# A change to a kernel

A Trainium2 kernel in Tile for eight cores. Each change is traced through the code before it is run; then its result is given, and at the end why.

## The reference

~~~python
import numpy as np
import jax
import jax.numpy as jnp
def _softmax(x, axis=-1):
    return jax.nn.softmax(x, axis=axis)
def _gelu(x):
    return jax.nn.gelu(x, approximate=True)
def _silu(x):
    return jax.nn.silu(x)
def _sigmoid(x):
    return jax.nn.sigmoid(x)
def _layernorm(x, axis=-1, eps=1e-05):
    m = jnp.mean(x, axis=axis, keepdims=True)
    v = jnp.var(x, axis=axis, keepdims=True)
    return (x - m) / jnp.sqrt(v + eps)
def _scatter_add(tgt, idx, src, axis=0):
    return tgt.at[idx].add(src)
def _segment_sum(src, seg, n):
    return jax.ops.segment_sum(src, seg, n)
kernel_name = 'mk_cond_seq_d1_seqx_r2_bbc130'
def setup_float32(seed: int=0):
    np.random.seed(seed)
    _w = jnp.asarray
    def _rec_inputs():
        import jax
        import jax.numpy as jnp
        _rk = jax.random.key(0)
        x = -0.0002928 + 1 * jax.random.normal(jax.random.fold_in(_rk, 1), (2, 2048, 512), jnp.float32)
        _lenS = 2048 - jax.random.randint(jax.random.fold_in(_rk, 7), (2,), 0, max(1, 2048 // 4) + 1, jnp.int32)
        _lenS2 = 2048 - jax.random.randint(jax.random.fold_in(_rk, 8), (2,), 0, max(1, 2048 // 4) + 1, jnp.int32)
        cond_1024 = 0.000887014 + 1.03683 * jax.random.normal(jax.random.fold_in(_rk, 11), (2, 512), jnp.float32)
        return (x, cond_1024)
    x, cond_1024 = _rec_inputs()
    def _L0_cond_setup():
        import jax, jax.numpy as jnp
        import numpy as np
        D = 512
        H = 16
        DH = D // H
        FF = int(D * 2.0)
        EPS = 1e-06
        def _ln(t):
            mu = jnp.mean(t, axis=-1, keepdims=True)
            var = jnp.mean((t - mu) ** 2, axis=-1, keepdims=True)
            return (t - mu) * jax.lax.rsqrt(var + EPS)
        key = jax.random.key(0)
        ks = jax.random.split(key, 16)
        B, L = (2, 1024)
        s = 0.02
        return {'x': jax.random.normal(ks[0], (B, L, D), jnp.float32), 'c': jax.random.normal(ks[1], (B, 1, D), jnp.float32), 'Wq': jax.random.normal(ks[2], (D, D), jnp.float32) * s, 'bq': jnp.zeros((D,), jnp.float32), 'Wk': jax.random.normal(ks[3], (D, D), jnp.float32) * s, 'bk': jnp.zeros((D,), jnp.float32), 'Wv': jax.random.normal(ks[4], (D, D), jnp.float32) * s, 'bv': jnp.zeros((D,), jnp.float32), 'Wo': jax.random.normal(ks[5], (D, D), jnp.float32) * s, 'bo': jnp.zeros((D,), jnp.float32), 'W1': jax.random.normal(ks[6], (D, FF), jnp.float32) * s, 'b1': jnp.zeros((FF,), jnp.float32), 'W2': jax.random.normal(ks[7], (FF, D), jnp.float32) * s, 'b2': jnp.zeros((D,), jnp.float32), 'Wada': jax.random.normal(ks[8], (D, 6 * D), jnp.float32) * s, 'bada': jnp.zeros((6 * D,), jnp.float32)}
    _L0_cond_all = _L0_cond_setup()
    _L0_cond_in = {k: v for k, v in _L0_cond_all.items() if k in ('Wq', 'bq', 'Wk', 'bk', 'Wv', 'bv', 'Wo', 'bo', 'W1', 'b1', 'W2', 'b2', 'Wada', 'bada')}
    del _L0_cond_all
    return {'x': x, 'cond_1024': cond_1024, 'L0_cond_Wq': _L0_cond_in['Wq'], 'L0_cond_bq': _L0_cond_in['bq'], 'L0_cond_Wk': _L0_cond_in['Wk'], 'L0_cond_bk': _L0_cond_in['bk'], 'L0_cond_Wv': _L0_cond_in['Wv'], 'L0_cond_bv': _L0_cond_in['bv'], 'L0_cond_Wo': _L0_cond_in['Wo'], 'L0_cond_bo': _L0_cond_in['bo'], 'L0_cond_W1': _L0_cond_in['W1'], 'L0_cond_b1': _L0_cond_in['b1'], 'L0_cond_W2': _L0_cond_in['W2'], 'L0_cond_b2': _L0_cond_in['b2'], 'L0_cond_Wada': _L0_cond_in['Wada'], 'L0_cond_bada': _L0_cond_in['bada']}
def reference_float32(x, cond_1024, L0_cond_Wq, L0_cond_bq, L0_cond_Wk, L0_cond_bk, L0_cond_Wv, L0_cond_bv, L0_cond_Wo, L0_cond_bo, L0_cond_W1, L0_cond_b1, L0_cond_W2, L0_cond_b2, L0_cond_Wada, L0_cond_bada):
    import jax
    import jax.numpy as jnp
    def _L0_cond_ref(x, c, Wq, bq, Wk, bk, Wv, bv, Wo, bo, W1, b1, W2, b2, Wada, bada):
        import jax, jax.numpy as jnp
        import numpy as np
        D = 512
        H = 16
        DH = D // H
        FF = int(D * 2.0)
        EPS = 1e-06
        def _ln(t):
            mu = jnp.mean(t, axis=-1, keepdims=True)
            var = jnp.mean((t - mu) ** 2, axis=-1, keepdims=True)
            return (t - mu) * jax.lax.rsqrt(var + EPS)
        B, L, _ = x.shape
        ada = jax.nn.silu(c) @ Wada + bada
        shift_msa, scale_msa, gate_msa, shift_mlp, scale_mlp, gate_mlp = jnp.split(ada, 6, axis=-1)
        h = _ln(x) * (1.0 + scale_msa) + shift_msa
        q = (h @ Wq + bq).reshape(B, L, H, DH)
        k = (h @ Wk + bk).reshape(B, L, H, DH)
        v = (h @ Wv + bv).reshape(B, L, H, DH)
        scale = 1.0 / np.sqrt(DH).astype(np.float32)
        scores = jnp.einsum('blhe,bshe->bhls', q, k)
        A = jax.nn.softmax(scale * scores, axis=-1)
        out = jnp.einsum('bhls,bshd->blhd', A, v)
        out = jnp.transpose(out, (0, 2, 1, 3)).reshape(B, L, H * DH)
        x = x + gate_msa * (out @ Wo + bo)
        h2 = _ln(x) * (1.0 + scale_mlp) + shift_mlp
        m = jax.nn.gelu(h2 @ W1 + b1, approximate=False) @ W2 + b2
        return x + gate_mlp * m
    x = _L0_cond_ref(x, cond_1024[:, None, :], L0_cond_Wq, L0_cond_bq, L0_cond_Wk, L0_cond_bk, L0_cond_Wv, L0_cond_bv, L0_cond_Wo, L0_cond_bo, L0_cond_W1, L0_cond_b1, L0_cond_W2, L0_cond_b2, L0_cond_Wada, L0_cond_bada)
    return x
_drawn_inputs = setup_float32
def setup_float32(seed=0):
    import zlib
    import numpy as np
    out = dict(_drawn_inputs(seed))
    spreads = {'L0_cond_bq': (0.0, 0.8),
     'L0_cond_bk': (0.0, 0.8),
     'L0_cond_bv': (0.0, 0.666),
     'L0_cond_bo': (0.0, 0.272),
     'L0_cond_b1': (0.0, 0.72),
     'L0_cond_b2': (0.0, 0.296),
     'L0_cond_bada': (0.0, 0.318)}
    factors = {'L0_cond_Wq': 8.0, 'L0_cond_Wk': 8.0, 'L0_cond_Wv': 3.212}
    for name, (base, spread) in spreads.items():
        noise = np.random.default_rng([zlib.crc32(name.encode()), seed]).standard_normal(out[name].shape)
        drawn = base * np.exp(spread * noise) if base else spread * noise
        out[name] = jnp.asarray(drawn.astype(out[name].dtype))
    for name, factor in factors.items():
        out[name] = (out[name] * factor).astype(out[name].dtype)
    return out
def setup_inputs():
    return {k: jnp.asarray(v).astype(jnp.bfloat16) for k, v in setup_float32(0).items()}
def reference(**inputs):
    out = reference_float32(**{k: v.astype(jnp.float32) for k, v in inputs.items()})
    return jax.tree.map(lambda v: v.astype(jnp.bfloat16), out)
~~~

## The kernel

This version passes the check below.

~~~python
from concourse import mybir
import concourse.bass as bass
from concourse.masks import make_identity
BF = mybir.dt.bfloat16
F32 = mybir.dt.float32
AF = mybir.ActivationFunctionType
OP = mybir.AluOpType
PE = mybir.EngineType.PE
ACT = mybir.EngineType.Activation
GROUPS = [list(range(8))]
D, L, FF = 512, 2048, 1024
EPS = 1e-6
SCALE = 32 ** -0.5
SHIFT = 400.0
SUM_MIN, SUM_MAX = 1e-28, 1e33
def input_shard_spec():
    hp = ("core_b", "hbm")
    return {
        "x": ("core_a", None, None),
        "L0_cond_Wada": (None, ("core_a", "core_b", "hbm")),
        "L0_cond_bada": (("core_a", "core_b", "hbm"),),
        "L0_cond_Wq": (None, hp),
        "L0_cond_Wk": (None, hp),
        "L0_cond_Wv": (None, hp),
        "L0_cond_bq": (hp,),
        "L0_cond_bk": (hp,),
        "L0_cond_bv": (hp,),
    }
def kernel(tc, ins, outs):
    nc = tc.nc
    x, cond = ins["x"], ins["cond_1024"]
    W = {k: ins["L0_cond_" + k] for k in
         ("Wq", "bq", "Wk", "bk", "Wv", "bv", "Wo", "bo", "W1", "b1", "W2", "b2", "Wada", "bada")}
    out = outs[0]
    pid = nc.partition_id()
    with tc.sbuf_pool(name="const", bufs=1) as cp, tc.sbuf_pool(name="work", bufs=2) as wp, \
            tc.psum_pool(name="ps", bufs=1) as ps, tc.manual_schedule():
        nc.scalar.preload_act_table_set("natural_log_exp_and_others")
        ident = cp.tile([128, 128], BF, name="ident")
        make_identity(nc, ident[:])
        bsel = nc.vector.partition_id() // 4
        xg = [cp.tile([128, 2, 2, 512], BF, name=f"xg{g}") for g in range(4)]
        rowa = cp.tile([16, 128], BF, name="rowa")
        rowb = cp.tile([16, 128], BF, name="rowb")
        wada = cp.tile([128, 4, 384], BF, name="wada")
        wqkv = cp.tile([128, 3, 4, 128], BF, name="wqkv")
        wo = cp.tile([128, 4, 512], BF, name="wo")
        w1 = cp.tile([128, 4, 1024], BF, name="w1")
        w2 = cp.tile([128, 8, 512], BF, name="w2")
        bvb = cp.tile([128, 128], BF, name="bvb")
        brow = cp.tile([128, 2, 512], BF, name="brow")
        xown = cp.tile([128, 4, 512], BF, name="xown")
        xv = x[0].rearrange("(i b m a t) d -> a b i t m d", b=2, m=2, a=2, t=2)
        def ldx(g, t, eng):
            eng.dma_start(out=xg[g][:, t], in_=xv[g // 2, g % 2, :, t])
        def row(v):
            return v.rearrange("(k p) -> k p", p=128)
        nc.scalar.dma_start(out=rowa[0:8, :], in_=cond.rearrange("b (k p) -> (b k) p", p=128))
        nc.scalar.dma_start(out=rowa[8:11, :], in_=row(W["bada"][:]))
        nc.sync.dma_start(out=wada[:], in_=W["Wada"][:, :].rearrange("(k p) d -> p k d", p=128))
        ldx(0, 0, nc.sync)
        ldx(0, 1, nc.sync)
        def ldw(i):
            return nc.sync.dma_start(out=wqkv[:, i], in_=W[("Wq", "Wk", "Wv")[i]][:, :].rearrange("(k p) d -> p k d", p=128))
        ldw(1)
        ldw(0)
        nc.scalar.dma_start(out=rowb[0:1, :], in_=row(W["bq"][:]))
        nc.scalar.dma_start(out=rowb[1:2, :], in_=row(W["bk"][:]))
        nc.scalar.dma_start(out=rowb[2:10, :], in_=row(W["b1"][:]))
        def late_loads():
            first = ldw(2)
            nc.sync.dma_start(out=bvb[:], in_=W["bv"][:].rearrange("(o d) -> o d", o=1).broadcast_to([128, 128]))
            for g in (1, 2, 3):
                for t in range(2):
                    ldx(g, t, nc.sync)
            nc.sync.dma_start(out=wo[:], in_=W["Wo"][:, :].rearrange("(k p) d -> p k d", p=128))
            nc.sync.dma_start(out=w1[:], in_=W["W1"][:, :].rearrange("(k p) d -> p k d", p=128))
            nc.sync.dma_start(out=w2[:], in_=W["W2"][:, :].rearrange("(k p) d -> p k d", p=128))
            for i, src in enumerate((W["bo"][:], W["b2"][:])):
                nc.sync.dma_start(out=brow[:, i, :], in_=src.rearrange("(o d) -> o d", o=1).broadcast_to([128, 512]))
            nc.sync.dma_start(
                out=xown[:],
                in_=x[0].rearrange("(j h p) d -> p h j d", j=4, p=128)[:, :, bass.ds(pid % 4, 1), :].rearrange("p h j d -> p h (j d)"))
            return first
        zeros = cp.tile([128, 512], BF, name="zeros")
        nc.vector.memset(zeros[:], 0.0)
        ones = cp.tile([128, 128], BF, name="ones")
        nc.vector.memset(ones[:], 1.0)
        mhalf = cp.tile([128, 4], F32, name="mhalf")
        nc.gpsimd.memset(mhalf[:], -0.5)
        QT = cp.tile([128, 4, 512], BF, name="QT")
        KT = cp.tile([128, 2048], BF, name="KT")
        VO = cp.tile([128, 16, 4, 64], BF, name="VO")
        nc.gpsimd.memset(VO[:].rearrange("p t h e -> p (t h) e")[:, :, 32:64], 1.0)
        Q2 = [cp.tile([128, 2, 512], BF, name=f"Q2_{h}") for h in range(2)]
        K2 = [cp.tile([128, 2048], BF, name=f"K2_{h}") for h in range(2)]
        nc.vector.memset(Q2[0][:], 0.0)
        nc.vector.memset(K2[0][:], 0.0)
        tail = []
        def mtile(name, shape=(128, 512), dt=F32):
            tag = "m"
            if tail:
                tail[0] += 1
                tag = "mS"[tail[0] % 2]
            return ps.tile(list(shape), dt, name=name, tag=tag, bufs=2)
        ada = cp.tile([128, 24], F32, name="ada")
        cols = cp.tile([128, 10], F32, name="cols")
        sc = cp.tile([128, 4, 2], BF, name="sc")
        ca = cp.tile([128, 11], F32, name="ca")
        every = cp.tile([128, 8, 6], F32, name="every")
        def cond1(during):
            pt = mtile("pt", dt=BF)
            nc.tensor.transpose(pt[:, 0:11], rowa[0:11, :], ident[0:11, 0:11])
            nc.vector.tensor_copy(out=ca[:], in_=pt[:, 0:11])
            sg = cp.tile([128, 8], F32, name="sg")
            nc.scalar.activation(out=sg[:], in_=ca[:, 0:8], func=AF.Exp, scale=-1.0)
            during()
            nc.vector.tensor_scalar_add(sg[:], sg[:], 1.0)
            nc.vector.reciprocal(out=sg[:], in_=sg[:])
            nc.vector.tensor_tensor(out=sc[:].rearrange("p k b -> p b k"), in0=sg[:].rearrange("p (b k) -> p b k", b=2),
                                    in1=ca[:, 0:8].rearrange("p (b k) -> p b k", b=2), op=OP.mult)
        def cond2():
            p = mtile("pa", (128, 3, 2))
            for m in range(3):
                for k in range(4):
                    nc.tensor.matmul(p[:, m, :], lhsT=wada[:, k, 128 * m:128 * m + 128], rhs=sc[:, k, :], start=(k == 0), stop=(k == 3))
            mine = cp.tile([128, 2, 3], F32, name="mine")
            made = nc.vector.tensor_tensor(out=mine[:].rearrange("p b m -> p m b"), in0=p[:],
                                           in1=ca[:, 8:11].unsqueeze(2).broadcast_to([128, 3, 2]), op=OP.add)
            with tc.collective(replica_groups=GROUPS, shared_outs=[every[:]], sems=1) as cc:
                (recv,) = cc.sems
                inc = cc.remote_dma_broadcast_einops(every[:], mine[:].rearrange("p b m -> p (b m)"), remote_sem=recv, repeat="R p f -> S p R f")
                cc.wait_inc(recv, inc, acquire=[every[:]])
            clear1()
            first = late_loads()
            tc.add_manual_dep(first.ins, made.ins.name, mybir.DependencyInfo(mybir.DependencyClass.Sync, mybir.DependencyReason.DATA),
                              reason="the bulk loads stay behind the small exchange")
        def cond3():
            pt = mtile("pt2", dt=BF)
            nc.tensor.transpose(pt[:, 0:10], rowb[0:10, :], ident[0:10, 0:10])
            nc.vector.tensor_copy(out=cols[:], in_=pt[:, 0:10])
            nc.vector.tensor_copy(out=ada[:].rearrange("p (r m) -> p r m", r=8), in_=every[:, :, bass.ds(bsel * 3, 3)])
        wqs = cp.tile([128, 3, 4, 128], BF, name="wqs")
        qkb = cp.tile([128, 2], F32, name="qkb")
        vb = cp.tile([128, 128], F32, name="vb")
        sh = cp.tile([128, 4], BF, name="sh")
        s1 = cp.tile([128, 4], F32, name="s1")
        def qkv_weights():
            nc.vector.tensor_scalar_add(s1[:], ada[:, 4:8], 1.0)
            nc.vector.tensor_copy(out=sh[:], in_=ada[:, 0:4])
            for k in range(4):
                nc.vector.tensor_scalar(out=wqs[:, 0:2, k, :], in0=wqkv[:, 0:2, k, :], scalar1=s1[:, k:k + 1], scalar2=None, op0=OP.mult)
            p = mtile("pb")
            for i in range(2):
                for k in range(4):
                    nc.tensor.matmul(p[:, i:i + 1], lhsT=wqkv[:, i, k, :], rhs=sh[:, k:k + 1], start=(k == 0), stop=(k == 3))
            nc.vector.tensor_tensor(out=qkb[:], in0=p[:, 0:2], in1=cols[:, 0:2], op=OP.add)
        def v_weights():
            for k in range(4):
                nc.vector.tensor_scalar(out=wqs[:, 2, k, :], in0=wqkv[:, 2, k, :], scalar1=s1[:, k:k + 1], scalar2=None, op0=OP.mult)
            shb = cp.tile([128, 4, 128], BF, name="shb")
            nc.vector.tensor_copy(out=shb[:], in_=sh[:].unsqueeze(2).broadcast_to([128, 4, 128]))
            p = mtile("pb2")
            for k in range(4):
                nc.tensor.matmul(p[:, 0:128], lhsT=shb[:, k, :], rhs=wqkv[:, 2, k, :], start=(k == 0), stop=(k == 3))
            nc.vector.tensor_tensor(out=vb[:], in0=p[:, 0:128], in1=bvb[:], op=OP.add)
        def rstd_act(mv, rs):
            n = rs.shape[1]
            lv = wp.tile([128, 4], F32, name="lv")
            nc.scalar.activation(out=lv[:, 0:n], in_=mv[:, :, 1], func=AF.Ln, bias=EPS)
            nc.scalar.activation(out=rs, in_=lv[:, 0:n], func=AF.Exp, scale=-0.5)
        def rstd_pool(mv, rs, R=slice(0, 128)):
            n = rs.shape[1]
            ve = wp.tile([128, 4], F32, name="ve")
            nc.vector.tensor_scalar_add(ve[R, 0:n], mv[:, :, 1], EPS)
            nc.gpsimd.tensor_tensor(out=rs, in0=ve[R, 0:n], in1=mhalf[R, 0:n], op=OP.pow)
        def neg_mean(mv, rs, nm):
            nc.vector.scalar_tensor_tensor(out=nm, in0=mv[:, :, 0], scalar=-1.0, in1=rs, op0=OP.mult, op1=OP.mult)
        xns, hTs, stat = {}, {}, {}
        def ln1_bn(g, hf, t):
            xf = xg[g][:].rearrange("p a b d -> p (a b) d")
            if t == 0:
                stat[g, hf] = [wp.tile([128, 2, 6], F32, name="st"), wp.tile([128, 2, 2], F32, name="mv"), wp.tile([128, 2], F32, name="rs")]
            nc.vector.bn_stats(out=stat[g, hf][0][:, t, :], in_=xf[:, 2 * hf + t, :])
        def ln1_rs(g, hf):
            st, mv, rs = stat[g, hf]
            for t in range(2):
                nc.vector.bn_aggr(out=mv[:, t, :], in_=st[:, t, :])
            (rstd_act if g < 2 else rstd_pool)(mv, rs[:])
        def ln1_stats(g, hf):
            for t in range(2):
                ln1_bn(g, hf, t)
            ln1_rs(g, hf)
        def ln1_xn(g, hf):
            if g not in xns:
                xns[g] = wp.tile([128, 4, 512], BF, name="xn")
            xn = xns[g]
            xf = xg[g][:].rearrange("p a b d -> p (a b) d")
            _, mv, rs = stat.pop((g, hf))
            nm = wp.tile([128, 2], F32, name="nm")
            neg_mean(mv, rs[:], nm[:])
            for t in range(2):
                o, x_ = xn[:, 2 * hf + t, :], xf[:, 2 * hf + t, :]
                if g == 0 and hf == 1:
                    nc.scalar.activation(out=o, in_=x_, func=AF.Identity, scale=rs[:, t:t + 1], bias=nm[:, t:t + 1])
                else:
                    eng = nc.gpsimd if (g > 0 and t == 1) else nc.vector
                    eng.tensor_scalar(out=o, in0=x_, scalar1=rs[:, t:t + 1], scalar2=nm[:, t:t + 1], op0=OP.mult, op1=OP.add)
        def tr1(g, t):
            if t == 0:
                hTs[g] = wp.tile([128, 4, 512], BF, name="hT", bufs=2)
            hT, xn = hTs[g], xns[g]
            p = ps.tile([128, 4, 128], BF, name="ptr0", tag="S", bufs=2) if g == 0 else mtile("ptr", (128, 4, 128), BF)
            for k in range(4):
                nc.tensor.transpose(p[:, k, :], xn[:, t, 128 * k:128 * k + 128], ident[:])
            if g < 3 or t % 2 == 1:
                nc.scalar.copy(out=hT[:, :, 128 * t:128 * t + 128], in_=p[:])
            else:
                nc.vector.tensor_copy(out=hT[:, :, 128 * t:128 * t + 128], in_=p[:])
        def proj(g):
            hT = hTs[g]
            a, b = g // 2, g % 2
            def nxt(t):
                if 0 < g < 3:
                    tr1(g + 1, t)
            p = mtile("pk")
            for k in range(4):
                nc.tensor.matmul(p[:], lhsT=wqs[:, 1, k, :], rhs=hT[:, k, :], start=(k == 0), stop=(k == 3))
            kc = slice(512 * g, 512 * g + 512)
            if g < 3:
                nc.scalar.activation(out=KT[:, kc], in_=p[:], func=AF.Identity, bias=qkb[:, 1:2])
            else:
                nc.vector.tensor_scalar(out=KT[:, kc], in0=p[:], scalar1=qkb[:, 1:2], scalar2=None, op0=OP.add)
            for j in range(2):
                nc.gpsimd.tensor_copy(out=K2[0][64 * j:64 * j + 32, kc], in_=KT[0:32, kc])
            if g == 1:
                ln1_stats(3, 0)
            yield 2048
            nxt(0)
            p = mtile("pq", (128, 2, 256))
            for k in range(4):
                nc.tensor.matmul(p[:], lhsT=wqs[:, 0, k, :], rhs=hT[:, k, :], start=(k == 0), stop=(k == 3))
            qc = slice(256 * b, 256 * b + 256)
            if g < 3:
                nc.scalar.activation(out=QT[:, 2 * a:2 * a + 2, qc], in_=p[:], func=AF.Identity, bias=qkb[:, 0:1])
            else:
                nc.vector.tensor_scalar(out=QT[:, 2 * a:2 * a + 2, qc], in0=p[:], scalar1=qkb[:, 0:1], scalar2=None, op0=OP.add)
            for j in range(2):
                nc.gpsimd.tensor_copy(out=Q2[0][64 * j:64 * j + 32, a, qc], in_=QT[0:32, 2 * a + j, qc])
            if g == 1:
                ln1_stats(3, 1)
            yield 2048
            nxt(1)
            p = mtile("pv", (128, 4, 128))
            for t in range(4):
                for k in range(4):
                    nc.tensor.matmul(p[:, t, :], lhsT=hT[:, k, 128 * t:128 * t + 128], rhs=wqs[:, 2, k, :], start=(k == 0), stop=(k == 3))
                if t == 1:
                    nxt(2)
                    yield 1024
            if g == 0:
                ln1_stats(1, 0)
                ln1_stats(1, 1)
            nc.vector.tensor_tensor(out=VO[:, 4 * g:4 * g + 4, :, 0:32], in0=p[:].rearrange("p t (h e) -> p t h e", h=4),
                                    in1=vb[:].rearrange("p (h e) -> p h e", h=4).unsqueeze(1).broadcast_to([128, 4, 4, 32]), op=OP.add)
            nxt(3)
            if g == 1:
                ln1_xn(3, 0)
                ln1_xn(3, 1)
            ready.append(g)
            if g == 3:
                replicate(1)
            yield 2048
        def clear1():
            nc.gpsimd.memset(Q2[1][:], 0.0)
            nc.gpsimd.memset(K2[1][:], 0.0)
        def replicate(h):
            for j in range(2):
                for a in range(2):
                    nc.sync.dma_start(out=Q2[h % 2][64 * j:64 * j + 32, a, :], in_=QT[32 * h:32 * h + 32, 2 * a + j, :])
                nc.sync.dma_start(out=K2[h % 2][64 * j:64 * j + 32, :], in_=KT[32 * h:32 * h + 32, :])
        b1c = cp.tile([128, 8], F32, name="b1c")
        b2r = cp.tile([128, 512], F32, name="b2r")
        xres = cp.tile([128, 4, 512], F32, name="xres")
        gm = cp.tile([128, 2, 512], BF, name="gm")
        def late():
            s2 = cp.tile([128, 4], F32, name="s2")
            sh2 = cp.tile([128, 4], BF, name="sh2")
            nc.vector.tensor_scalar_add(s2[:], ada[:, 16:20], 1.0)
            nc.vector.tensor_copy(out=sh2[:], in_=ada[:, 12:16])
            dgs = []
            for n, c0 in enumerate((8, 20)):
                dg = wp.tile([128, 4, 128], BF, name="dg", bufs=2)
                for m in range(4):
                    nc.vector.tensor_scalar(out=dg[:, m, :], in0=ident[:], scalar1=ada[:, c0 + m:c0 + m + 1], scalar2=None, op0=OP.mult)
                dgs.append(dg)
            yield "d", 2
            yield "lock"
            for n, dg in enumerate(dgs):
                p = mtile("pg")
                nc.tensor.matmul(p[:], lhsT=ones[:], rhs=dg[:].rearrange("p a b -> p (a b)"), start=True, stop=True)
                nc.vector.tensor_copy(out=gm[:, n, :], in_=p[:])
                yield 512
            for k in range(4):
                nc.vector.tensor_tensor(out=wo[:, k, :], in0=wo[:, k, :], in1=gm[:, 0, :], op=OP.mult)
            bor = cp.tile([128, 512], F32, name="bor")
            nc.gpsimd.tensor_tensor(out=bor[:], in0=brow[:, 0, :], in1=gm[:, 0, :], op=OP.mult)
            for c in range(4):
                nc.gpsimd.tensor_tensor(out=xres[:, c, :], in0=xown[:, c, :], in1=bor[:], op=OP.add)
            nc.gpsimd.tensor_tensor(out=b2r[:], in0=brow[:, 1, :], in1=gm[:, 1, :], op=OP.mult)
            for k in range(8):
                nc.gpsimd.tensor_tensor(out=w2[:, k, :], in0=w2[:, k, :], in1=gm[:, 1, :], op=OP.mult)
            p = mtile("pb1")
            for m in range(8):
                for k in range(4):
                    nc.tensor.matmul(p[:, m:m + 1], lhsT=w1[:, k, 128 * m:128 * m + 128], rhs=sh2[:, k:k + 1], start=(k == 0), stop=(k == 3))
                if m % 2:
                    yield 512
            nc.vector.tensor_tensor(out=b1c[:], in0=p[:, 0:8], in1=cols[:, 2:10], op=OP.add)
            for k in range(4):
                nc.vector.tensor_scalar(out=w1[:, k, :], in0=w1[:, k, :], scalar1=s2[:, k:k + 1], scalar2=None, op0=OP.mult)
            yield "unlock", 2
        def q_cols(h, part, j, c0, c1):
            q = Q2[h % 2][64 * j:64 * j + 64]
            if h < 3:
                return q[:, part, c0:c1]
            return q.rearrange("p a (m i) -> p a m i", m=4)[:, :, :, 64 * part:64 * part + 64]
        def s_unit(h, part, segs):
            s = ps.tile([128, 2, 512], F32, name="S", bufs=2)
            for kt, c0, c1, off in segs:
                for j in range(2):
                    for c in range(2):
                        o = s[64 * c:64 * c + 64, j, off:off + c1 - c0]
                        if h == 3:
                            o = o.rearrange("p (a m i) -> p a m i", a=2, m=4)
                        nc.tensor.matmul(o, lhsT=K2[h % 2][64 * j:64 * j + 64, 128 * kt + 64 * c:128 * kt + 64 * c + 64],
                                         rhs=q_cols(h, part, j, c0, c1), start=True, stop=True, skip_group_check=True)
            p = wp.tile([128, 2, 512], BF, name="P", bufs=8)
            nc.scalar.activation(out=p[:], in_=s[:], func=AF.Exp, scale=SCALE, bias=-SHIFT)
            return p
        acc = {}
        def av_unit(h, part, segs, p):
            if (h, part) not in acc:
                acc[h, part] = ps.tile([128, 2, 512], F32, name="acc")
                if (h, part) == (0, 0):
                    for r in range(2):
                        nc.tensor.matmul(acc[h, part][:, r, :], lhsT=zeros[:, 0:128], rhs=zeros[:], start=True, stop=False, skip_group_check=True)
            o = acc[h, part]
            for kt, c0, c1, off in segs:
                for r in range(2):
                    for j in range(2):
                        nc.tensor.matmul(o[64 * j:64 * j + 64, r, c0:c1], lhsT=VO[64 * r:64 * r + 64, kt, h, :],
                                         rhs=p[64 * r:64 * r + 64, j, off:off + c1 - c0],
                                         start=(kt == 0 and (h, part) != (0, 0)), stop=False, skip_group_check=True)
        heads = {}
        lo = cp.tile([128, 16], F32, name="lo")
        hi = cp.tile([128, 16], F32, name="hi")
        nc.gpsimd.memset(lo[:], 1.0)
        nc.gpsimd.memset(hi[:], 1.0)
        pick = cp.tile([128, 128], BF, name="pick")
        nc.gpsimd.memset(pick[:], 0.0)
        for j in range(2):
            nc.gpsimd.memset(pick[64 * j + 32:64 * j + 64, :], 1.0)
        def bad_rows(o, R):
            bad = cp.tile([128, 2, 16], BF, name="bad")
            nc.vector.tensor_scalar(out=bad[:, 0, :], in0=lo[:], scalar1=SUM_MIN, scalar2=None, op0=OP.is_lt)
            nc.vector.tensor_scalar(out=bad[:, 1, :], in0=hi[:], scalar1=SUM_MAX, scalar2=None, op0=OP.is_gt)
            p = mtile("pbad")
            nc.tensor.matmul(p[:, 0:32], lhsT=pick[:], rhs=bad[:].rearrange("p a b -> p (a b)"), start=True, stop=True)
            nc.vector.tensor_reduce(out=o, in_=p[R, 0:32], op=OP.max, axis=mybir.AxisListType.X)
        def normalize(h, part):
            o = acc.pop((h, part))
            if h not in heads:
                heads[h] = wp.tile([128, 4, 128], BF, name="A")
            A = heads[h]
            t0 = wp.tile([128, 512], F32, name="t0", bufs=1)
            t1 = wp.tile([128, 512], F32, name="t1", bufs=1)
            if (h, part) == (3, 1):
                nc.scalar.copy(out=t0[:], in_=o[:, 0, :])
            else:
                nc.vector.tensor_copy(out=t0[:], in_=o[:, 0, :])
            nc.vector.tensor_tensor(out=t1[:], in0=o[:, 1, :], in1=t0[:], op=OP.add)
            zt = wp.tile([128, 16, 32], F32, name="zt", bufs=1)
            nc.vector.transpose(zt[:].rearrange("p a b -> p (a b)"), t1[:])
            rc = wp.tile([128, 16], F32, name="rc", bufs=1)
            nc.vector.tensor_scalar(out=rc[:], in0=zt[:, :, 0], scalar1=SUM_MIN, scalar2=SUM_MAX, op0=OP.max, op1=OP.min)
            nc.vector.reciprocal(out=rc[:], in_=rc[:])
            rz = wp.tile([128, 512], F32, name="rz", bufs=1)
            nc.vector.transpose(rz[:].rearrange("p (a b) -> p a b", b=32), rc[:].unsqueeze(2).broadcast_to([128, 16, 32]))
            for j in range(2):
                ov, zv = t1[64 * j:64 * j + 32, :], rz[64 * j + 32:64 * j + 64, :]
                if h < 3:
                    q = 64 * part + 32 * j
                    nc.vector.tensor_tensor(out=A[q:q + 32].rearrange("p a b -> p (a b)"), in0=ov, in1=zv, op=OP.mult)
                else:
                    for a in range(2):
                        q = 64 * a + 32 * j
                        nc.vector.tensor_tensor(out=A[q:q + 32, :, 64 * part:64 * part + 64],
                                                in0=ov.rearrange("p (a m i) -> p a m i", a=2, m=4)[:, a],
                                                in1=zv.rearrange("p (a m i) -> p a m i", a=2, m=4)[:, a], op=OP.mult)
            nc.vector.tensor_tensor(out=lo[:], in0=lo[:], in1=zt[:, :, 0], op=OP.min)
            nc.vector.tensor_tensor(out=hi[:], in0=hi[:], in1=zt[:, :, 0], op=OP.max)
        us, xbs, ges = {}, {}, {}
        class Prod:
            def __init__(self, name):
                self.p = [mtile(f"{name}{r}") for r in range(1 if tail else 2)]
            def mm(self, rows, cols, lhsT, rhs, start, stop):
                if len(self.p) == 1:
                    nc.tensor.matmul(self.p[0][rows, cols], lhsT=lhsT, rhs=rhs, start=start, stop=stop)
                    return
                for r in range(2):
                    for c in range(rows.start, rows.stop, 64):
                        nc.tensor.matmul(self.p[r][c:c + 64, cols], lhsT=lhsT[64 * r:64 * r + 64, c - rows.start:c - rows.start + 64],
                                         rhs=rhs[64 * r:64 * r + 64], start=start, stop=stop, skip_group_check=True)
            def add(self, out, view, other):
                if len(self.p) == 2:
                    t = wp.tile([128, 512], F32, name="two")
                    nc.vector.tensor_tensor(out=view(t), in0=view(self.p[0]), in1=other, op=OP.add)
                    other = view(t)
                nc.vector.tensor_tensor(out=out, in0=view(self.p[-1]), in1=other, op=OP.add)
        def norm2(x1, R):
            st = wp.tile([128, 2, 6], F32, name="st")
            mv = wp.tile([128, 2, 2], F32, name="mv")
            rs = wp.tile([128, 2], F32, name="rs")
            nm = wp.tile([128, 2], F32, name="nm")
            nc.vector.bn_stats(out=st[R, 0, :], in_=x1[R, :])
            nc.vector.bn_aggr(out=mv[R, 0, :], in_=st[R, 0, :])
            rstd_pool(mv[R, 0:1, :], rs[R, 0:1], R)
            neg_mean(mv[R, 0:1, :], rs[R, 0:1], nm[R, 0:1])
            xn = wp.tile([128, 512], BF, name="xn2")
            nc.vector.tensor_scalar(out=xn[R, :], in0=x1[R, :], scalar1=rs[R, 0:1], scalar2=nm[R, 0:1], op0=OP.mult, op1=OP.add)
            xb = wp.tile([128, 512], F32, name="xb", bufs=4)
            nc.gpsimd.tensor_tensor(out=xb[R, :], in0=x1[R, :], in1=b2r[R, :], op=OP.add)
            return xn, xb
        def turn2(xn, R):
            n = R.stop - R.start
            q = mtile("ptr2", (128, 4, 128), BF)
            for k in range(4):
                nc.tensor.transpose(q[:, k, 0:n], xn[R, 128 * k:128 * k + 128], ident[R, R])
            h2 = wp.tile([128, 4, 128], BF, name="h2")
            nc.vector.tensor_copy(out=h2[:, :, 0:n], in_=q[:, :, 0:n])
            return h2
        def post_a(blk):
            h, r0, n = blk
            R = slice(r0, r0 + n)
            A = heads[h]
            yield "lock"
            p = Prod("po")
            for k in range(4):
                p.mm(R, slice(0, 512), A[:, k, R], wo[:, k, :], k == 0, k == 3)
                yield 4 * n
            x1 = wp.tile([128, 512], F32, name="x1", bufs=2)
            p.add(x1[R, :], lambda t: t[R, :], xres[R, h, :])
            yield "unlock", 2
            xn, xbs[blk] = norm2(x1, R)
            yield "d", 5
            yield "lock"
            yield "mark"
            h2 = turn2(xn, R)
            yield 512
            yield "d", 1
            yield "mark"
            u = us[blk] = wp.tile([128, 8, 128], F32, name="u", bufs=3)
            for hf in range(2):
                p = Prod("pu")
                for m in range(4):
                    for k in range(4):
                        f = 512 * hf + 128 * m
                        p.mm(slice(0, 128), slice(128 * m, 128 * m + n), w1[:, k, f:f + 128], h2[:, k, 0:n], k == 0, k == 3)
                        if k == 1:
                            yield 400
                    if m < 3:
                        yield 400
                def view(t):
                    return t[:, :].rearrange("p (m n) -> p m n", m=4)[:, :, 0:n]
                p.add(u[:, 4 * hf:4 * hf + 4, 0:n], view, b1c[:, 4 * hf:4 * hf + 4].unsqueeze(2).broadcast_to([128, 4, n]))
                if tail and r0 + n > 64 and h == 3:
                    gelu_half(blk, hf)
                elif hf == 0:
                    yield "d", 1
            yield "unlock", 2
        def gelu_half(blk, hf):
            n = blk[2]
            if blk not in ges:
                ges[blk] = wp.tile([128, 8, 128], BF, name="ge", bufs=3)
            nc.scalar.activation(out=ges[blk][:, 4 * hf:4 * hf + 4, 0:n], in_=us[blk][:, 4 * hf:4 * hf + 4, 0:n], func=AF.Gelu)
        def gelu(*blks):
            for blk in blks:
                for hf in range(2):
                    gelu_half(blk, hf)
            yield "d", 3
        ov = out.rearrange("b (j h p) d -> h p (b j) d", j=4, p=128)
        anybad = cp.tile([128, 1], mybir.dt.int32, name="anybad")
        def gather(R, y, w):
            G = wp.tile([128, 8, w], BF, name=f"G{w}", tag="G", bufs=2)
            with tc.collective(replica_groups=GROUPS, shared_outs=[G[R]], sems=1) as cc:
                (recv,) = cc.sems
                inc = cc.remote_dma_broadcast_einops(G[R], y, remote_sem=recv, repeat="R p f -> S p R f")
                cc.wait_inc(recv, inc, acquire=[G[R]])
            return G
        def exact():
            tail.clear()
            every_row = slice(0, 128)
            Ax = xg[0][:].rearrange("p a b (c d) -> p (a b c) d", d=128)
            for h in range(4):
                O = xg[2][:, h // 2, h % 2, :]
                H = slice(32 * h, 32 * h + 32)
                QTf = QT[:].rearrange("p a b -> p (a b)")
                with tc.For_i(0, 16, 1) as t:
                    qx = wp.tile([128, 128], BF, name="qx", bufs=1)
                    nc.vector.tensor_copy(out=qx[H, :], in_=QTf[H, bass.ds((t % 4) * 512 + (t // 4) * 128, 128)])
                    sx = [ps.tile([128, 2, 512], F32, name="S", bufs=2) for _ in range(2)]
                    top = wp.tile([128, 2], F32, name="top", bufs=1)
                    for c in range(4):
                        nc.tensor.matmul(sx[c // 2][:, c % 2, :], lhsT=qx[H, :], rhs=KT[H, 512 * c:512 * c + 512], start=True, stop=True)
                    for c in range(2):
                        nc.vector.tensor_reduce(out=top[:, c:c + 1], in_=sx[c][:], op=OP.max, axis=mybir.AxisListType.XY)
                    nb = wp.tile([128, 1], F32, name="nb", bufs=1)
                    nc.vector.tensor_tensor(out=nb[:], in0=top[:, 0:1], in1=top[:, 1:2], op=OP.max)
                    nc.vector.tensor_scalar(out=nb[:], in0=nb[:], scalar1=-SCALE, scalar2=None, op0=OP.mult)
                    acx = ps.tile([128, 2, 512], F32, name="acc")
                    for c in range(2):
                        px = wp.tile([128, 2, 512], BF, name="P", bufs=8)
                        nc.scalar.activation(out=px[:], in_=sx[c][:], func=AF.Exp, scale=SCALE, bias=nb[:])
                        for b in range(2):
                            tp = mtile("tp", (128, 4, 128), BF)
                            for k in range(4):
                                nc.tensor.transpose(tp[:, k, :], px[:, b, 128 * k:128 * k + 128], ident[:])
                            pt = wp.tile([128, 4, 128], BF, name="ptx", bufs=2)
                            nc.vector.tensor_copy(out=pt[:], in_=tp[:])
                            for k in range(4):
                                kt = 8 * c + 4 * b + k
                                nc.tensor.matmul(acx[:, 0, 0:64], lhsT=pt[:, k, :], rhs=VO[:, kt, h, :], start=(kt == 0), stop=(kt == 15))
                    rx = wp.tile([128, 1], F32, name="rx", bufs=1)
                    nc.vector.reciprocal(out=rx[:], in_=acx[:, 0, 32:33])
                    nc.vector.tensor_scalar(out=O[:, bass.ds(t * 32, 32)], in0=acx[:, 0, 0:32], scalar1=rx[:], scalar2=None, op0=OP.mult)
                tp = mtile("tp", (128, 4, 128), BF)
                for k in range(4):
                    nc.tensor.transpose(tp[:, k, :], O[:, 128 * k:128 * k + 128], ident[:])
                nc.vector.tensor_copy(out=Ax[:, 4 * h:4 * h + 4, :], in_=tp[:])
            yx = xg[1][:].rearrange("p a b d -> p (a b d)")
            with tc.For_i(0, 4, 1) as h:
                p = mtile("po")
                for k in range(4):
                    nc.tensor.matmul(p[:], lhsT=Ax[:, bass.ds(h * 4 + k, 1), :].rearrange("p a b -> p (a b)"), rhs=wo[:, k, :], start=(k == 0), stop=(k == 3))
                x1 = wp.tile([128, 512], F32, name="x1", bufs=2)
                nc.vector.tensor_tensor(out=x1[:], in0=p[:], in1=xres[:, bass.ds(h, 1), :].rearrange("p a b -> p (a b)"), op=OP.add)
                xn, xb = norm2(x1, every_row)
                h2 = turn2(xn, every_row)
                g = wp.tile([128, 8, 128], BF, name="ge", bufs=3)
                u = wp.tile([128, 8, 128], F32, name="u", bufs=3)
                for hf in range(2):
                    p = mtile("pu", (128, 4, 128))
                    for m in range(4):
                        for k in range(4):
                            f = 512 * hf + 128 * m
                            nc.tensor.matmul(p[:, m, :], lhsT=w1[:, k, f:f + 128], rhs=h2[:, k, :], start=(k == 0), stop=(k == 3))
                    nc.vector.tensor_tensor(out=u[:, 4 * hf:4 * hf + 4, :], in0=p[:],
                                            in1=b1c[:, 4 * hf:4 * hf + 4].unsqueeze(2).broadcast_to([128, 4, 128]), op=OP.add)
                    nc.scalar.activation(out=g[:, 4 * hf:4 * hf + 4, :], in_=u[:, 4 * hf:4 * hf + 4, :], func=AF.Gelu)
                p = mtile("py")
                for k in range(8):
                    nc.tensor.matmul(p[:], lhsT=g[:, k, :], rhs=w2[:, k, :], start=(k == 0), stop=(k == 7))
                nc.vector.tensor_tensor(out=yx[:, bass.ds(h * 512, 512)], in0=p[:], in1=xb[:], op=OP.add)
            for h in range(4):
                G = gather(every_row, yx[:, 512 * h:512 * h + 512], 512)
                nc.sync.dma_start(out=ov[h], in_=G[:])
        def post_b(blk):
            h, r0, n = blk
            R = slice(r0, r0 + n)
            ge, xb = ges[blk], xbs[blk]
            yield "lock"
            p = Prod("py")
            for k in range(8):
                p.mm(R, slice(0, 512), ge[:, k, 0:n], w2[:, k, :], k == 0, k == 7)
                if k < 7:
                    yield 4 * n
            yield "mark"
            last = blk == blocks[4]
            w = 514 if last else 512
            y = wp.tile([128, 514], BF, name="y")
            if last:
                nc.vector.memset(y[R, 512:514], 0.0)
                bad_rows(y[R, 512:513], R)
            p.add(y[R, 0:512], lambda t: t[R, :], xb[R, :])
            yield "unlock", 2
            G = gather(R, y[R, 0:w], w)
            nc.sync.dma_start(out=ov[h, R], in_=G[R, :, 0:512])
            if last:
                f = cp.tile([128, 1], F32, name="f")
                nc.vector.tensor_reduce(out=f[R, :], in_=G[R, :, 512], op=OP.max, axis=mybir.AxisListType.X)
                nc.vector.tensor_copy(out=anybad[R, :], in_=f[R, :])
            yield 0
        def warm(n):
            p = mtile("wm")
            for _ in range(n):
                nc.tensor.matmul(p[:], lhsT=zeros[:, 0:128], rhs=zeros[:], start=True, stop=True)
        def drain(gen):
            for _ in gen:
                pass
        def chain(*gens):
            for g in gens:
                yield from g
        def half(kp, b):
            return (0, 0, [(2 * kp, 256 * b, 256 * b + 256, 0), (2 * kp + 1, 256 * b, 256 * b + 256, 256)])
        def full(h, a, kts):
            return [(h, a, [(kt, 0, 512, 0)]) for kt in kts]
        units = [(0, half(kp, 0)) for kp in range(2)]
        units += [(1, half(kp, 0)) for kp in range(2, 4)] + [(1, half(kp, 1)) for kp in range(4)]
        units += [(2, u) for u in full(0, 0, range(8, 12))] + [(3, u) for u in full(0, 0, range(12, 16)) + full(0, 1, range(16))]
        for h in range(1, 4):
            for a in range(2):
                units += [(3, u) for u in full(h, a, range(16))]
        warm(4)
        cond1(lambda: ln1_bn(0, 0, 0))
        warm(3)
        ln1_bn(0, 0, 1)
        cond2()
        ln1_rs(0, 0)
        ln1_stats(0, 1)
        ln1_xn(0, 0)
        ln1_xn(0, 1)
        warm(8)
        for t in range(4):
            tr1(0, t)
        cond3()
        qkv_weights()
        v_weights()
        ready = []
        drain(proj(0))
        ln1_xn(1, 0)
        ln1_xn(1, 1)
        def group1():
            for t in range(4):
                tr1(1, t)
                if t < 2:
                    ln1_stats(2, t)
                yield 512
            ln1_xn(2, 0)
            ln1_xn(2, 1)
            yield from proj(1)
        LAG = 3
        pend = []
        left = {(h, a): 16 for h in range(4) for a in range(2)}
        blocks = [(0, 0, 128), (1, 0, 128), (2, 0, 128), (3, 0, 64), (3, 64, 64)]
        def retire():
            u = pend.pop(0)
            av_unit(*u)
            ha = u[0:2]
            left[ha] -= 1
            if left[ha] == 0:
                normalize(*ha)
                return ha
        fill = [[0, chain(group1(), proj(2), proj(3), late()), False]]
        credit = 0
        lock = [None, 0]
        def step(i):
            for st in fill[:3]:
                if st[0] > i or (st[2] and (lock[0] or lock[1] > i)):
                    continue
                if st[2]:
                    lock[0], st[2] = st, False
                r = next(st[1], None)
                if r is None:
                    fill.remove(st)
                elif r == "lock":
                    if lock[0] is not st:
                        st[2] = True
                elif r == "mark":
                    pass
                elif isinstance(r, tuple):
                    if r[0] == "unlock":
                        lock[:] = [None, i + r[1]]
                    else:
                        st[0] = i + r[1]
                else:
                    return r
                return 0
        def run(*gens):
            for g in gens:
                for _ in g:
                    pass
        last_a = post_a(blocks[3])
        def until(gen, mark=True):
            for r in gen:
                if mark and r == "mark":
                    return
        def after(i, ha):
            h, part = ha
            if part == 1 and h < 3:
                if h < 2:
                    replicate(h + 2)
                fill.append([i + 5, post_a(blocks[h]), False])
                if h == 1:
                    fill[-1][1] = chain(fill[-1][1], iter([("d", 3)]), gelu(blocks[0], blocks[1]), post_b(blocks[0]))
                if h == 2:
                    fill.append([i + 6, post_b(blocks[1]), False])
            if ha == (3, 0):
                fill.insert(0, [i + 5, last_a, False])
        for i, (need, u) in enumerate(units):
            while need not in ready:
                step(i)
            pend.append((*u, s_unit(*u)))
            for _ in range(2):
                if len(pend) > (LAG if pend[0][0:2] in acc else LAG + 2):
                    ha = retire()
                    if ha is not None:
                        after(i, ha)
            credit = min(credit + (1500 if i < 24 else 500), 1600 if i < 24 else 510)
            while credit > 0:
                r = step(i)
                if r is None:
                    break
                credit -= r
        k = len(units)
        others = [st for st in fill if st[1] is not last_a]
        while pend:
            if len(pend) > 1:
                for _ in range(2):
                    for st in others:
                        next(st[1], None)
            retire()
        tail.append(0)
        for st in others:
            run(st[1])
        run(gelu(blocks[2]))
        for st in fill:
            if st[1] is last_a:
                run(last_a)
        run(gelu(blocks[3]))
        b2_, b3_, b4_ = (post_b(blocks[n]) for n in (2, 3, 4))
        a4 = post_a(blocks[4])
        run(b2_)
        until(a4)
        until(b3_)
        until(a4)
        run(b3_)
        run(a4, b4_)
        with tc.If(nc.values_load(anybad[64:65, 0:1]) > 0):
            exact()
~~~

## The check

Each version is built for the chip and then run in the instruction-level simulator with its race detector on. The run must end, and the outputs must be finite and agree with the reference within bounds. A version can fail by a data race, a semaphore race, a deadlock, NaN or inf, wrong values, a read of memory that it has not written, or a refusal by the build. The simulator fills memory that was never written with NaN and refuses most reads of bytes that still belong to an earlier tile. Tile gives a tile its slot at its first write; tiles of one tag take their slots in the order in which the code first writes them, while other ready work may be reordered; a deadlock over slots is found when the kernel is built. The race detector takes semaphore waits and drains, with what follows from them, as order. Queue order serves between TensorE's matmuls and transposes, except in the row-tile case below; on another engine it does not order a compute instruction's write after an earlier compute instruction's read, whatever the distance. It also counts as data races, when nothing orders them, two engines on one PSUM bank and 32-partition quadrant, reads included; two matmuls from different row tiles of one tiling mode into one bank and quadrant; and two Pool instructions in which different Q7 cores both read or both write the same 16 partitions, the cores being counted from each operand's start partition. A wait on an engine's compute instruction covers its earlier compute instructions. Most reads of SBUF or PSUM bytes last written under another tensor's name are refused, padding included.

## Change 1, to the kernel above

~~~diff
--- before.py
+++ after.py
@@ -11,8 +11,8 @@
 D, L, FF = 512, 2048, 1024
 EPS = 1e-6
 SCALE = 32 ** -0.5
-SHIFT = 400.0
-SUM_MIN, SUM_MAX = 1e-28, 1e33
+SHIFT = 80.0
+SUM_MIN, SUM_MAX = 1e-31, 1e33
 def input_shard_spec():
     hp = ("core_b", "hbm")
     return {
~~~

### Trace

1. The diff has one hunk. `SHIFT = 400.0` becomes 80.0; it is read only in `s_unit`, as `bias=-SHIFT` of the Exp that fills tile `P`. `SUM_MIN` goes from 1e-28 to 1e-31; it is read in `bad_rows` (`is_lt` on `lo`) and in `normalize` (the clamp of `rc`). No tag, bank, semaphore, shape or index is altered.

2. Score size first. `Wq` and `Wk` have spread 0.02*8 = 0.16. The ada scale and shift have variance about 0.07 + 0.10 = 0.17 each. The token-varying part of a q or k element is then about 0.16*sqrt(512)*1.08 = 3.9, and the scaled score spreads by about 3.9*3.9 = 15 (32 terms, times 32^-0.5). A common part from the shift and bias, about 1.7 per element, adds some units per row.

3. At 400 a row's maximum is typically near 55, so exp(55-400) is zero in fp32. The sums are 0, below 1e-28, so `bad` is 1 and `anybad` is positive, and `exact()` rewrote every output. At 80 the sum is about e^-25, or 1e-11, and the flag should stay 0. The answer then comes from the fast path, whose values were formerly overwritten.

4. Does Exp overflow at 80? That needs a scaled score above 168. Over some 1.3e8 pairs the largest sum of 32 products reaches about 42 units, so 42*15/5.7 is near 114, perhaps 130 with the common part. e^50 is 5e21, finite in bf16 and fp32.

5. Is a small row lost? A short q of norm about 12 gives row spread 8.6 and maximum about 29, less a few units. The sum is around e^-55, or 1e-24, above 1e-31 (which means a maximum near 8.6). At that limit the smallest normal, 1e-38, is still 1e-7 of the sum, so dropped terms do not matter. The reciprocals lie between 1e-33 and 1e31, both representable. A row outside the window sets the flag and takes `exact()`, so the window fails safe.

6. Is the fast path itself right, now that nothing overwrites it? `x` is split as token = 16i+8b+4m+2a+t. `QT[:, 2a+t, 256b+128m+i]` holds that token. The reference reshapes (head, token, 32), so row i of a head needs feature 32*(8b+4m+2a+t)+d: chunk 2b+m, inner 64a+32t+d. `normalize` writes `A[64*part+32*j + d]` with columns 128*(2b+m)+i, which agrees. For h = 3 the `(a m i)` view takes i in halves of 64; rows 64*a+32*j agree again.

7. Are all 32 contraction terms there? `Q2` and `K2` hold 32 rows plus 32 zeroed rows per j, so K = 64 adds zero. First unit: kt 0 and 1 at offsets 0 and 256, columns 0 to 256. Head 0 part 0 has 2+2+4+8 = 16 units, as `left` says; kt 0 to 7 are visited for both column halves and kt 8 to 15 full, each once. The zero matmul with `start=True` opens both r banks, and later writes add. Other parts use `start` at kt 0, covering the same 512 columns in each j half.

8. Normalisation: `VO` columns 32 to 63 are ones, so partitions 64j+32 to 64j+63 carry the sum. After the 32x32 transpose `zt[:, :, 0]` is the sum of column 32a+i; the second transpose returns the reciprocal to that column. Value-row entries are clamped to finite numbers and never used. In `bad_rows`, `pick` is zero on value rows, so negative values in `lo` cannot raise the flag.

9. The untaken branch: `bad_rows` follows the last `normalize`; column 512 of `y` is gathered, `f` reduces it, and `anybad[64:65]` is written before `values_load`. When it is 0 the If is skipped, and the gathered blocks, rows 0–127 for h 0–2 and 0–63 plus 64–127 for h 3, cover `ov`.

10. Orders and banks are unchanged, and both constants are float immediates of unaltered instructions. The riskiest point is the fast result being delivered; steps 6 to 8 close its mapping and steps 4 and 5 its range. The forecast is a pass, the residue being the estimated score tail and bf16 error.

Verdict before the run: it passes the check (chance of passing: 90 in 100).

### Result

The version passed the check.

## Why change 1 passed

A near version produced NaN or inf:

~~~text
concourse.bass_interp.WorkerFailure: Worker process crashed during simulation: 1 (exit code 1), 2 (exit code 1), 3 (exit code 1), 4 (exit code 1), 5 (exit code 1), 6 (exit code 1), 7 (exit code 1), 8 (exit code 1)
Worker 1 raised bass_rust.NonfiniteError: dt.float32@S_394_set:[[1024, 128], [1, 1024]]_acted has 95338 nonfinite elements, 72.73712158203125%
(The other workers' errors are in this exception's `raised`, and on stderr.)
~~~

From that version to this one:

~~~diff
--- before.py
+++ after.py
@@ -12,6 +12,6 @@
 EPS = 1e-6
 SCALE = 32 ** -0.5
-SHIFT = -100.0
-SUM_MIN, SUM_MAX = 1e-28, 1e33
+SHIFT = 80.0
+SUM_MIN, SUM_MAX = 1e-31, 1e33
 def input_shard_spec():
     hp = ("core_b", "hbm")
~~~

The easiest place to break is the Exp in `s_unit`, `activation(out=p[:], in_=s[:], func=AF.Exp, scale=SCALE, bias=-SHIFT)`, with no per-row maximum subtracted. The rule, from the code and fp32 range: exp overflows past about 88.7, so a scaled score must stay below `SHIFT` + 88.7.

In the near version `SHIFT = -100.0` made the bias +100, so every scaled score above about -11.3 overflowed. Its message names an `S` tile after activation with 95338 nonfinite elements of 131072, or 72.7%. With a score spread near 15, the estimate for scores above -11.3 is about 77%, which fits.

At 80 the limit is about 168.7, above the estimated extreme of 111 to 130. At the low end, `scalar1=SUM_MIN, scalar2=SUM_MAX` keeps the reciprocal finite, and `bad_rows` sends a sum below 1e-31 to `exact()`.

At 400 a score near 55 gives exp(-345), zero in fp32, so that version very likely returned `exact()`'s result. Here the fast path is likely delivered; the pass message does not show which branch ran.

On a chip. No chip run of this version is shown, and a pass in the simulator leaves that open.

The trace in hindsight. Steps 4 and 5 decided it, with step 6 for the mapping. Step 4, "42*15/5.7 is near 114": it is about 111. Step 5, "spread 8.6": 12*3.9/5.66 is about 8.3. Step 5, "A row outside the window sets the flag and takes `exact()`": false at the top in the simulator, where an Exp past 88.7 stops the run at the activation, as the near version's message shows; only sums below 1e-31 or finite sums above 1e33 reach the flag. The score ranges rested on estimated statistics; the result settles that no Exp overflowed, and that the outputs agree. Whether the flag stayed 0 is not shown.

To carry over. When a constant softmax shift changes, compare the largest scaled score with shift plus 88.7 and the smallest row sum with the guard's limit, and recheck the path that the guard will now let through.
